# A change to a kernel

A Trainium2 kernel in Tile for eight cores. Each change is traced through the code before it is run; then its result is given, and at the end why.

## The inputs

From the reference program:

~~~python
kernel_name = 'mk_xattn_seq_d2_seqx_r4_65af5c'
~~~

The reference program's inputs, by name, type and shape, before any split over the cores:

~~~text
x: bfloat16 [4, 1024, 256]
ctx_1024: bfloat16 [4, 154, 256]
L0_xattn_Wq1: bfloat16 [256, 256]
L0_xattn_Wkv1: bfloat16 [256, 512]
L0_xattn_Wo1: bfloat16 [256, 256]
L0_xattn_bo1: bfloat16 [256]
L0_xattn_Wq2: bfloat16 [256, 256]
L0_xattn_Wkv2: bfloat16 [256, 512]
L0_xattn_Wo2: bfloat16 [256, 256]
L0_xattn_bo2: bfloat16 [256]
L0_xattn_Wff1: bfloat16 [256, 2048]
L0_xattn_bff1: bfloat16 [2048]
L0_xattn_Wff2: bfloat16 [1024, 256]
L0_xattn_bff2: bfloat16 [256]
L0_xattn_ln1_s: bfloat16 [256]
L0_xattn_ln1_b: bfloat16 [256]
L0_xattn_ln2_s: bfloat16 [256]
L0_xattn_ln2_b: bfloat16 [256]
L0_xattn_ln3_s: bfloat16 [256]
L0_xattn_ln3_b: bfloat16 [256]
L1_xattn_Wq: bfloat16 [256, 256]
L1_xattn_bq: bfloat16 [256]
L1_xattn_Wk: bfloat16 [256, 256]
L1_xattn_bk: bfloat16 [256]
L1_xattn_Wv: bfloat16 [256, 256]
L1_xattn_bv: bfloat16 [256]
~~~

## The kernel

This version passes the check below. Parts that the changes do not touch are left out, as marked.

~~~python
from collections import deque
from concourse import mybir, bass
F32 = mybir.dt.float32
BF = mybir.dt.bfloat16
I32 = mybir.dt.int32
U32 = mybir.dt.uint32
AF = mybir.ActivationFunctionType
ALU = mybir.AluOpType
AX = mybir.AxisListType
ET = mybir.EngineType
EPS = 1e-5
NK = 154
LIMIT = 60.0
def input_shard_spec():
    return {
        "x": (("core_a", "core_b"), None, None),
# ... lines 17 to 93 stand in the diff
    half = pid % 2
    W = lambda n: ins["L0_xattn_" + n]
    L = lambda n: ins["L1_xattn_" + n]
    flow = Flow()
    lead = []
    with (
        tc.sbuf_pool(name="const", bufs=1) as cp,
        tc.sbuf_pool(name="work", bufs=1) as wk,
        tc.sbuf_pool(name="pbuf", bufs=7) as pp,
        tc.psum_pool(name="spool", bufs=2) as sp,
        tc.psum_pool(name="upool", bufs=2) as up,
        tc.psum_pool(name="mpool", bufs=2) as mp,
    ):
        mm = nc.tensor.matmul
        tp = nc.tensor.transpose
        wide = [False]
        turn = [0]
        def ps(dt=F32):
            n = 512 if dt == F32 else 1024
            if wide[0]:
                turn[0] += 1
                if turn[0] % 2:
# ... lines 116 to 192 left out
        def rstd_pow(var, n, tag):
            rs = wk.tile([128, n], F32, name="rs" + tag, tag="rs" + tag, bufs=2)
            ve = wk.tile([128, n], F32, name="ve" + tag, tag="ve" + tag, bufs=2)
            nc.vector.tensor_scalar(ve[:], var, EPS, None, op0=ALU.add)
# ... lines 197 to 203 left out
        def ln1_transpose(i, act=False):
# ... lines 205 to 208 left out
            for k in range(2):
                if act and k:
                    nc.scalar.activation(zT[i][:, k, :], pt[:, k, :], AF.Identity, scale=s1f[:, k : k + 1], bias=b1f[:, k : k + 1])
                else:
                    nc.vector.tensor_scalar(zT[i][:, k, :], pt[:, k, :], s1[:, k : k + 1], b1[:, k : k + 1], op0=ALU.mult, op1=ALU.add)
# ... lines 214 to 219 left out
        def proj_kq0(g):
# ... lines 221 to 223 left out
            flow.made.add(("k", 0, g // 2, g))
        def proj_k(i, gg):
            pk = proj(None, [(wk1p, 2 * gg, i), (wk1p, 2 * gg + 1, i)])
            nc.vector.tensor_copy(kTt[i - 1][gg][:], pk)
            flow.made.add(("k", i, gg))
        def proj_q1(gg):
# ... lines 230 to 232 left out
            flow.made.add(("q1", gg))
        def proj_v(i):
# ... lines 235 to 239 left out
            flow.made.add(("v", i))
        def attn1_items(n, kp_major, ub, done, shift=None):
            c, qs = n // 2, slice(n % 2 * 128, n % 2 * 128 + 128)
            order = [(g, kp) for kp in range(4) for g in range(4)] if kp_major else [(g, kp) for g in range(4) for kp in range(4)]
            utile, left = {}, {g: 4 for g in range(4)}
            span = 4 if kp_major else 2
            todo = []
            def values():
                for g, kp, pt in todo:
                    flow.need(lead[0], ("v", kp))
                    b, a = divmod(g, span)
                    if b not in utile:
                        utile[b] = up.tile([128, 512], F32, name="u", tag="u")
                    u = utile[b][:, 128 * a : 128 * a + 128]
                    for kk in range(2):
                        for j in range(4):
                            mm(
                                u[32 * j : 32 * j + 32, :],
                                lhsT=va[kp][:, kk, 4 * g + j, :],
                                rhs=pt[:, j // 2, j % 2, kk, :],
                                start=left[g] == 4 and kk == 0 and a == 0,
                                stop=left[g] == 1 and kk == 1,
                                skip_group_check=True,
                            )
                    left[g] -= 1
                for g in dict.fromkeys(g for g, _, _ in todo):
                    if g % span == span - 1 and left[g] == 0:
                        gs = list(range(g + 1 - span, g + 1))
                        nc.vector.tensor_copy(ub[:, gs[0] : g + 1, :], utile[g // span][:, 0 : 128 * span].rearrange("p (a n) -> p a n", a=span))
                        done(gs)
                todo.clear()
            def make(g, kp):
                box = {}
                def scores():
                    flow.need(lead[0], ("k", 0, g // 2, g) if kp == 0 else ("k", kp, g // 2))
                    if c == 1:
                        flow.need(lead[0], ("q1", g // 2))
                    st = sp.tile([128, 2, 2, 2, 128], F32, name="s", tag="s")
                    box["s"] = st
                    for kk in range(2):
                        for j in (0, 2, 1, 3):
                            r = slice(64 * (j // 2), 64 * (j // 2) + 64)
                            o = st[:, j // 2, j % 2, kk, :]
                            mm(o, lhsT=kT(kp, g)[r, kk * 128 : (kk + 1) * 128], rhs=qp[c][r, j % 2, g, qs], start=True, stop=shift is None)
                            if shift is not None:
                                mm(o, lhsT=shift[0][:, 4 * g + j, :], rhs=shift[1][:], start=False, stop=True)
# ... lines 286 to 296 stand in the diff
        k2T = cp.tile([128, 4, 160], BF, name="k2T")
        k2r = cp.tile([128, 16, 32], BF, name="k2r")
        k2a = cp.tile([128, 2, 4, 128], BF, name="k2a")
        v2a = cp.tile([128, 16, 32], BF, name="v2a")
        v2r = cp.tile([128, 4, 128], BF, name="v2r")
        tailmask = cp.tile([128, 32], BF, name="tailmask")
        mrow = cp.tile([128, 4, 32], BF, name="mrow")
        m1T = cp.tile([128, 2, 257], BF, name="m1T")
        aL = cp.tile([128, 2, 160], BF, name="aL")
        c0 = cp.tile([128, 160], BF, name="c0")
        vL = cp.tile([128, 2, 256], BF, name="vL")
        wvLT = cp.tile([128, 2, 256], BF, name="wvLT")
        xb1 = cp.tile([128, 4, 256], F32, name="xb1")
        spread = cp.tile([16, 512], BF, name="spread")
        selh = cp.tile([128, 32], BF, name="selh")
        p3s = [cp.tile([128, 160], BF, name=f"p3{t}") for t in range(2)]
        box = {}
        def idle(n):
# ... lines 315 to 321 stand in the diff
            pad(wk2p, wkv2[:, :, 0:256], g)
            g.memset(qp[1][:].bitcast(U32), 0)
            g.memset(k2r[:].bitcast(U32), 0)
            g.memset(k2a[:].bitcast(U32), 0)
            g.memset(v2a[:, :, 16:32], 1.0)
            g.memset(v2r[:], 0.0)
            g.memset(mrow[:], 0.0)
            g.memset(mrow[0:1, :, 0:26], 1.0)
            g.memset(c0[:], 0.0)
        def pool_late():
            g = nc.gpsimd
            for t in range(4):
                g.tensor_tensor(xb1[:, t, :], x_all[:, t, :], bo1[:], op=ALU.add)
            g.memset(spread[:], 1.0)
            g.affine_select(out=spread[:], in_=spread[:], pattern=[[1, 512]], compare_op=ALU.is_ge, fill=0.0, base=0, channel_multiplier=-32)
            g.affine_select(out=spread[:], in_=spread[:], pattern=[[-1, 512]], compare_op=ALU.is_ge, fill=0.0, base=31, channel_multiplier=32)
            g.memset(wq2p[:, :, :, 16:32], 0.0)
            pad(wq2p, wq2[:], g)
            g.memset(selh[:], 1.0)
            g.affine_select(out=selh[:], in_=selh[:], pattern=[[-32, 32]], compare_op=ALU.is_ge, fill=0.0, base=0, channel_multiplier=1)
            g.affine_select(out=selh[:], in_=selh[:], pattern=[[32, 32]], compare_op=ALU.is_ge, fill=0.0, base=31, channel_multiplier=-1)
            for t in range(2):
                g.memset(p3s[t][:, NK:160], 0.0)
        def late_loads():
            for t, ap in ((wo1, W("Wo1")), (wo2, W("Wo2"))):
                nc.gpsimd.memset(t[:], 0.0)
                v = ap.rearrange("(g j i) n -> j i g n", j=4, i=16)
                for j in range(4):
                    nc.sync.dma_start(out=t[32 * j : 32 * j + 16, :, :], in_=v[j])
                if t is wo1:
                    box["s2"], box["b2"] = colvec("s2", W("ln2_s"), nc.sync), colvec("b2", W("ln2_b"), nc.sync)
            box["s3"], box["b3"] = colvec("s3", W("ln3_s"), nc.sync), colvec("b3", W("ln3_b"), nc.sync)
            box["bo2"] = bcast("bo2", W("bo2"))
            box["bff2"] = bcast("bff2", W("bff2"))
            box["wff1"] = wload("wff1", W("Wff1"), 2, 2048, nc.sync)
            box["wff2"] = wload("wff2", W("Wff2"), 8, 256, nc.sync)
            nc.gpsimd.memset(bff1[:], 0.0)
            nc.sync.dma_start(out=bff1[0:1, :], in_=W("bff1")[1024:2048].rearrange("(o n) -> o n", o=1))
            nc.sync.dma_start(out=bff1c[:], in_=W("bff1")[0:1024].rearrange("(k p) -> p k", p=128))
        def ctx_side():
            pt = ps(BF)[:, 0:320].rearrange("p (k n) -> p k n", k=2)
            for k in range(2):
                tp(pt[:, k, 0:128], ctx[:, 0, k * 128 : (k + 1) * 128], ident[:])
                tp(pt[:, k, 128:160], ctx[0:32, 1, k * 128 : (k + 1) * 128], ident[0:32, 0:32])
# ... lines 366 to 372 stand in the diff
                    g = 2 * gg + a
# ... lines 374 to 380 stand in the diff
                nc.gpsimd.tensor_copy(k2a[r, j % 2, :, :], k2T[r, :, 0:128])
            pv = ps()[:, 0:256]
# ... lines 383 to 389 stand in the diff
            mm(pv[:, 256:288], lhsT=mrow[:], rhs=ones[:, 0:32], start=True, stop=True)
            nc.vector.tensor_copy(tailmask[:], pv[:, 256:288])
            v = pv[:, 0:256].rearrange("p (g h d) -> p g h d", g=4, d=16)
            for j in range(4):
                r = slice(32 * j, 32 * j + 32)
# ... lines 395 to 414 stand in the diff
                    mm(pa[:, 160 * f : 160 * f + 160], lhsT=m1T[:, k, f * 128 : (f + 1) * 128], rhs=cT[:, k, :], start=k == 0, stop=k == 1)
            for k in range(2):
# ... lines 417 to 430 stand in the diff
        def norm_max(dst, srcs, n):
            sqs = []
            for ap in srcs:
                m = ap.shape[1]
# ... lines 435 to 446 stand in the diff
                yield from norm_max(mxk[:, i : i + 1], srcs, 256)
            yield from norm_max(mxq[:, 0:1], [kq0[g][:, 1:2, :] for g in range(4)], 256)
# ... lines 449 to 454 stand in the diff
            nc.vector.tensor_reduce(t[:, 1:2], mxq[:], axis=AX.X, op=ALU.max)
            nc.vector.tensor_reduce(t[:, 2:3], mx2[:, 1:5], axis=AX.X, op=ALU.max)
            nc.vector.tensor_tensor(t[:, 3:4], t[:, 0:1], t[:, 1:2], op=ALU.mult)
            nc.vector.tensor_tensor(t[:, 4:5], mx2[:, 0:1], t[:, 2:3], op=ALU.mult)
            ok = wk.tile([128, 2], BF, name="vok", tag="vok")
            nc.vector.tensor_scalar(ok[:], t[:, 3:5], (8.0 * LIMIT) ** 2, None, op0=ALU.is_le)
            pm = ps()
            mm(pm[0:1, 0:2], lhsT=ones[:, 0:1], rhs=ok[:], start=True, stop=True)
# ... lines 463 to 469 stand in the diff
            G, T = us.shape[1], n // 128
            sm = ps()
            for t in range(T):
                for g in range(G):
                    c = 4 * (t * G + g)
                    mm(sm[:, c : c + 4], lhsT=us[:, g, t * 128 : (t + 1) * 128], rhs=ident[:, 16:128:32], start=True, stop=True)
# ... lines 476 to 509 stand in the diff
                mm(po, lhsT=aT[:, g, :], rhs=wo[:, g, :], start=g == 0, stop=g == 3)
            nc.vector.tensor_tensor(xr[:], po, res, op=ALU.add)
        def post(n, aT, sel=None):
            c, t = n // 2, n % 2
            sfx = str(t)
            x1 = wk.tile([128, 256], F32, name="x1", tag="x1" + sfx)
            out_proj(aT[:], wo1, xb1[:, 2 * c + t, :], x1)
            zzT = wk.tile([128, 2, 128], BF, name="zzT", tag="zzT" + sfx, bufs=2)
            yield from layer_norm_T(x1, box["s2"], box["b2"], zzT, sfx)
            x1b = wk.tile([128, 256], F32, name="x1b", tag="x1b" + sfx)
            nc.gpsimd.tensor_tensor(x1b[:], x1[:], box["bo2"][:], op=ALU.add)
            q2 = wk.tile([128, 4, 128], BF, name="q2", tag="q2" + sfx, bufs=2)
            pq = ps().rearrange("p (g n) -> p g n", g=4)
            for g in range(4):
# ... lines 524 to 534 stand in the diff
                    r = slice(32 * (h % 4), 32 * (h % 4) + 32)
                    sx = ps()[:, 0:NK]
                    mm(sx, lhsT=q2[r, h // 4, :], rhs=k2T[r, h // 4, 0:NK], start=True, stop=True)
                    nc.vector.tensor_reduce(m2[:, h : h + 1], sx, axis=AX.X, op=ALU.max, negate=True)
                pt = ps(BF)[0:16, 0:128]
                tp(pt, m2[:], ident[:])
                mT = wk.tile([16, 128], BF, name="mT2", tag="mT2")
                nc.vector.tensor_copy(mT[:], pt)
            last = mT is None
            pr = wk.tile([128, 4, 128], BF, name="pr", tag="pr" + sfx)
            sr = ps().rearrange("p (g n) -> p g n", g=4)
            for g in range(4):
                mm(sr[:, g, :], lhsT=k2r[:, 4 * g : 4 * g + 4, :], rhs=q2[:, g, :], start=True, stop=last)
# ... lines 548 to 554 stand in the diff
                def scores():
                    s = sp.tile([128, 2, 4, 128], F32, name="s", tag="s")
                    bx["s"] = s
                    for a in range(2):
                        g = 2 * gg + a
                        for j in (0, 2, 1, 3):
                            r = slice(64 * (j // 2), 64 * (j // 2) + 64)
                            mm(s[:, j // 2, 2 * a + j % 2, :], lhsT=k2a[r, j % 2, g, :], rhs=q2[r, g, :], start=True, stop=last)
                            if not last:
                                mm(s[:, j // 2, 2 * a + j % 2, :], lhsT=sel[:, 4 * g + j, :], rhs=mT[:], start=False, stop=True)
                def act():
# ... lines 566 to 572 stand in the diff
            for g in range(4):
                mm(u[:, g, :], lhsT=v2r[:, g, :], rhs=pr[:, g, :], start=g == 0, stop=True, skip_group_check=True)
            for g in range(4):
# ... lines 576 to 582 stand in the diff
            out_proj(aT2[:], wo2, x1b[:], x2)
            zzT = wk.tile([128, 2, 128], BF, name="zzT", tag="zzT" + sfx, bufs=2)
            yield from layer_norm_T(x2, box["s3"], box["b3"], zzT, sfx)
            x2b = wk.tile([128, 256], F32, name="x2b", tag="x2b" + sfx)
            nc.gpsimd.tensor_tensor(x2b[:], x2[:], box["bff2"][:], op=ALU.add)
            hT = wk.tile([128, 8, 128], BF, name="hT", tag="hT" + sfx, bufs=2)
            def make_ff(fp):
                bx = {}
                def scores():
                    pf = sp.tile([128, 2, 4, 128], F32, name="s", tag="s")
                    bx["s"] = pf
                    for w, off in ((0, 1024), (1, 0)):
                        for i in range(2):
                            col = off + (2 * fp + i) * 128
                            if w == 0:
                                mm(pf[:, w, i, :], lhsT=bff1[:, col - 1024 : col - 896], rhs=ones[:, 0:128], start=True, stop=False)
                            for k in range(2):
                                mm(pf[:, w, i, :], lhsT=box["wff1"][:, k, col : col + 128], rhs=zzT[:, k, :], start=w == 1 and k == 0, stop=k == 1)
                def act():
                    th = wk.tile([128, 2, 128], BF, name="th", tag="th" + sfx, bufs=2)
                    nc.scalar.activation(th[:], bx["s"][:, 0, 0:2, :], AF.Tanh, scale=0.851)
                    bx["th"] = th
                def after():
                    a = wk.tile([128, 2, 128], BF, name="ga", tag="ga" + sfx, bufs=2)
                    nc.vector.scalar_tensor_tensor(a[:], bx["th"][:], 1.0, bx["s"][:, 0, 0:2, :], op0=ALU.add, op1=ALU.mult)
# ... lines 608 to 617 stand in the diff
            for f in range(8):
# ... lines 619 to 631 stand in the diff
            for k in range(2):
                mm(s, lhsT=x3T[:, k * 128 : (k + 1) * 128], rhs=aL[:, k, 0:NK], start=False, stop=k == 1)
            nm = wk.tile([128, 1], F32, name="nm", tag="nm" + sfx)
            nc.vector.tensor_reduce(nm[:], s, axis=AX.X, op=ALU.max, negate=True)
            p3 = p3s[t]
            sm = wk.tile([128, 1], F32, name="sm", tag="sm" + sfx)
# ... lines 638 to 656 stand in the diff
        b1f = cp.tile([128, 2], F32, name="b1f")
        def finish_groups(n):
            count = [0]
# ... lines 660 to 671 stand in the diff
            def stats(i):
# ... lines 673 to 721 stand in the diff
            nc.vector.memset(mhalf[:], -0.5)
            nc.gpsimd.memset(wq1p[:, :, :, 16:32], 0.0)
            nc.gpsimd.affine_select(out=ident[:], in_=ones[:, 0:128], pattern=[[-1, 128]], compare_op=ALU.is_equal, fill=0.0, base=0, channel_multiplier=1)
            nc.vector.memset(wk1p[:, :, :, 16:32], 0.0)
            nc.gpsimd.memset(qp[0][:].bitcast(U32), 0)
            nc.vector.memset(va[0][:, :, :, 16:32], 1.0)
            pad(wq1p, wq1[:], nc.gpsimd)
            nc.gpsimd.tensor_copy(s1f[:], s1[:])
            nc.gpsimd.tensor_copy(b1f[:], b1[:])
            for i in range(1, 4):
                nc.gpsimd.memset(va[i][:, :, :, 16:32], 1.0)
            wide[0] = True
            warm = ps()
            for _ in range(26):
                mm(warm[:, 0:256], lhsT=ones[:, 0:128], rhs=ones[:], start=True, stop=True)
            ln1_stats(0)
            sd = wk.tile([128, 2], F32, name="sd", tag="sd")
            nc.scalar.activation(sd[:], mv1[:, 0:2, 1], AF.Sqrt, bias=epsc[:])
            dummy = wk.tile([128, 1], F32, name="dummy", tag="dummy")
            nc.scalar.activation(dummy[:], epsc[:], AF.Exp)
            rs0 = wk.tile([128, 2], F32, name="rsq", tag="rsq")
            pad(wk1p, wkv1[:, :, 0:256], nc.vector)
            nc.vector.reciprocal(rs0[:], sd[:])
            ln1_apply(0, nc.vector, rs0)
            ln1_transpose(0, act=True)
            idle(4)
            pk = proj(None, [(wk1p, 0, 0), (wq1p, 0, 0)])
            idle(10)
            nc.vector.tensor_copy(kq0[0][:, 0, :], pk[:, 0, :])
            nc.scalar.copy(kq0[0][:, 1, :], pk[:, 1, :])
            pad_q(0, [0])
            flow.made.add(("k", 0, 0, 0))
            wide[0] = False
            lead.append(flow.add(first(), rank=0))
            items = [it for pair in zip(*(attn1_items(n, True, ub[n], finish_groups(n)) for n in range(2))) for it in pair]
            ahead = items[1].scores
            def second():
                ahead()
                proj_kq0(1)
# ... lines 761 to 776 stand in the diff
            sel = cp.tile([16, 16, 128], BF, name="sel")
            nc.gpsimd.memset(sel[:], 1.0)
            nc.gpsimd.affine_select(out=sel[:], in_=sel[:], pattern=[[-1, 16], [0, 128]], compare_op=ALU.is_equal, fill=0.0, base=0, channel_multiplier=1)
            for n in range(4):
                c, qs = n // 2, slice(n % 2 * 128, n % 2 * 128 + 128)
                m1 = wk.tile([128, 16], BF, name="m1", tag="m1")
                for h in range(16):
                    r = slice(32 * (h % 4), 32 * (h % 4) + 32)
                    s = sp.tile([128, 4, 256], F32, name="s", tag="s")
                    for i in range(4):
                        mm(s[:, i, :], lhsT=qT(c, h // 4)[r, qs], rhs=kT(i, h // 4)[r, :], start=True, stop=True)
                    nc.vector.tensor_reduce(m1[:, h : h + 1], s[:].rearrange("p a n -> p (a n)"), axis=AX.X, op=ALU.max, negate=True)
                pt = ps(BF)[0:16, 0:128]
                tp(pt, m1[:], ident[:])
                mT = wk.tile([16, 128], BF, name="mT", tag="mT")
                nc.vector.tensor_copy(mT[:], pt)
                for it in attn1_items(n, False, ub[n], lambda gs: None, (sel, mT)):
                    it.scores()
                    it.act()
                    it.after()
                for _ in normalize(ub[n][:], aT[n][:], 128):
                    pass
                for _ in post(n, aT[n], sel):
                    pass
        ov = outs[0].rearrange("b s f -> (b s) f").rearrange("(r p t) f -> p r t f", r=8, p=128)
        with tc.collective(replica_groups=[list(range(8))], shared_outs=[every[:]], sems=2) as cc:
# ... lines 803 to 809 left out
~~~

## The check

Each version is built for the chip and then run in the instruction-level simulator with its race detector on. The run must end, and the outputs must be finite and agree with the reference within bounds. A version can fail by a data race, a semaphore race, a deadlock, NaN or inf, wrong values, a read of memory that it has not written, or a refusal by the build. The simulator fills memory that was never written with NaN and refuses most reads of bytes that still belong to an earlier tile. Tile gives a tile its slot at its first write; tiles of one tag take their slots in the order in which the code first writes them, while other ready work may be reordered; a deadlock over slots is found when the kernel is built. The race detector takes semaphore waits and drains, with what follows from them, as order. Queue order serves between TensorE's matmuls and transposes, except in the row-tile case below; on another engine it does not order a compute instruction's write after an earlier compute instruction's read, whatever the distance. It also counts as data races, when nothing orders them, two engines on one PSUM bank and 32-partition quadrant, reads included; two matmuls from different row tiles of one tiling mode into one bank and quadrant; and two Pool instructions in which different Q7 cores both read or both write the same 16 partitions, the cores being counted from each operand's start partition. A wait on an engine's compute instruction covers its earlier compute instructions. Most reads of SBUF or PSUM bytes last written under another tensor's name are refused, padding included.

## Change 1, to the kernel above

~~~diff
--- before.py
+++ after.py
@@ -17,77 +17,111 @@
         "ctx_1024": (("core_a", "core_b"), None, None),
     }
 class Item:
-    def __init__(self, scores, act, after, cost):
-        self.scores, self.act, self.after, self.cost, self.done = scores, act, after, cost, False
+    def __init__(self, scores, act, after, pe=0.26, cost=0.905, after_pe=None, after_dve=0.0):
+        self.scores, self.act, self.after = scores, act, after
+        self.pe, self.cost, self.after_pe, self.after_dve = pe, cost, after_pe, after_dve
+        self.stream = None
 class Flow:
+    SEM, SWITCH = 0.1, 0.11
     def __init__(self):
-        self.now, self.credit = 0.0, 0.0
+        self.pe = self.act = self.dve = 0.0
         self.streams, self.extra = [], deque()
-        self.immediate = False
+        self.slots = deque([0.0, 0.0], maxlen=2)
+        self.banks = deque([0.0, 0.0], maxlen=2)
+        self.mode = None
         self.made = set()
+        self.immediate = self.last = False
+    def add(self, gen, rank=1, delay=0.0):
+        s = [gen, self.pe + delay, rank]
+        self.streams.append(s)
+        return s
+    def use_pe(self, dt, after, mode):
+        start = max(self.pe, after) + (self.SWITCH if mode != self.mode else 0.0)
+        self.mode = mode
+        self.pe = start + dt
+        return self.pe + self.SEM
+    def step(self, s):
+        try:
+            y = next(s[0])
+        except StopIteration:
+            self.streams.remove(s)
+            return
+        if isinstance(y, list):
+            self.extra.extend(y)
+            y[-1].stream = s
+            s[1] = float("inf")
+            return
+        pe, act, dve, lat = y
+        t = s[1]
+        if pe:
+            t = self.use_pe(pe, max(t, self.banks[0]), "m")
+        if act:
+            self.act = max(self.act, t) + act
+            t = self.act + self.SEM
+        if dve:
+            self.dve = max(self.dve, t) + dve
+            t = self.dve + self.SEM
+        if pe:
+            self.banks.append(t)
+        s[1] = t + lat
     def need(self, stream, *what):
         while not self.made.issuperset(what):
-            if self.step(stream) is None:
-                raise AssertionError(what)
-    def add(self, gen, delay=0.0, rank=1):
-        s = [gen, self.now + delay, rank]
-        self.streams.append(s)
-        return s
-    def step(self, s):
-        try:
-            pe, delay = next(s[0])
-        except StopIteration:
-            self.streams.remove(s)
-            return 0.0
-        s[1] = self.now + delay
-        return pe
-    def fill(self, dt):
-        self.credit = min(self.credit + 0.45 * dt, 0.9)
-        before = self.credit
-        for s in sorted(self.streams, key=lambda s: s[2]):
-            if s in self.streams and s[1] <= self.now and self.credit > 0.1:
-                self.credit -= 1.23 * self.step(s)
-        if before - self.credit < 0.13:
-            self.idle(2)
-            self.credit -= 0.13
-    def attend(self, items):
-        items = deque(items)
-        def take():
-            it = self.extra.popleft() if self.extra and items else (items.popleft() if items else None)
-            if it is not None:
-                it.scores()
-            return it
-        ahead = [take(), take()]
-        while ahead[0] is not None:
-            it = ahead.pop(0)
-            it.act()
-            ahead.append(take())
+            self.step(stream)
+    def issue(self, it):
+        it.scores()
+        t = self.use_pe(it.pe, self.slots[0], "s")
+        it.act()
+        self.act = max(self.act, t) + it.cost
+        end = self.act + self.SEM
+        if it.after_pe is None:
             it.after()
-            it.done = True
-            self.now += it.cost
-            self.fill(it.cost)
-    def drain(self):
-        while self.streams or self.extra:
-            while self.extra:
-                it = self.extra.popleft()
-                it.scores()
-                it.act()
-                it.after()
-                it.done = True
-            if self.streams:
-                s = min(self.streams, key=lambda s: s[1])
-                self.now = max(self.now, s[1])
-                self.now += 0.2 * self.step(s)
+            if it.after_dve:
+                self.dve = max(self.dve, end) + it.after_dve
+                end = self.dve + self.SEM
+            self.slots.append(end)
+        else:
+            self.slots.append(end)
+            self.pending.append((end, it))
+        if it.stream is not None:
+            it.stream[1] = end
+    def run(self, items=()):
+        items, self.pending = deque(items), deque()
+        while items or self.extra or self.pending or self.streams:
+            if not items and not self.pending and not self.last:
+                self.last = True
+                self.tail()
+            now = self.pe + 0.02
+            choice = []
+            if items or self.extra:
+                q = self.extra if self.extra else items
+                choice.append((self.slots[0], 0, lambda: self.issue(q.popleft())))
+            if self.pending:
+                choice.append((self.pending[0][0], 1, self.finish))
+            for s in self.streams:
+                if s[1] < float("inf"):
+                    choice.append((s[1], 2 + s[2], lambda s=s: self.step(s)))
+            ready = [c for c in choice if c[0] <= now]
+            if ready:
+                min(ready, key=lambda c: (c[1], c[0]))[2]()
+                continue
+            t = min(c[0] for c in choice)
+            if t - self.pe > 0.3:
+                self.idle(int((t - self.pe) / 0.135))
+            self.pe = max(self.pe, t)
+    def finish(self):
+        end, it = self.pending.popleft()
+        if it.after():
+            t = self.use_pe(it.after_pe, end, "v")
+            if it.after_dve:
+                self.dve = max(self.dve, t) + it.after_dve
     def request(self, *its):
         if self.immediate:
             for it in its:
                 it.scores()
                 it.act()
                 it.after()
-            return
-        self.extra.extend(its)
-        while not its[-1].done:
-            yield 0.0, 0.3
+        else:
+            yield list(its)
 def kernel(tc, ins, outs):
     nc = tc.nc
     pid = nc.sync.partition_id()
@@ -286,11 +320,14 @@
                 def act():
                     p = pp.tile([128, 2, 2, 2, 128], BF, name="p", tag="p")
                     nc.scalar.activation(p[:], box["s"][:], AF.Exp, scale=0.125)
-                    todo.append((g, kp, p))
+                    box["p"] = p
                 def after():
-                    if len(todo) == 2:
-                        values()
-                return Item(scores, act, after, 0.9)
+                    todo.append((g, kp, box["p"]))
+                    if len(todo) < 2:
+                        return False
+                    values()
+                    return True
+                return Item(scores, act, after, after_pe=0.26, after_dve=0.35 if kp == 3 and g % span == span - 1 else 0.0)
             return [make(g, kp) for g, kp in order]
         cT = cp.tile([128, 2, 160], BF, name="cT")
         cTr = cp.tile([128, 2, 4, 32], BF, name="cTr")
@@ -315,7 +352,10 @@
             d = ps()
             for _ in range(n):
                 mm(d[:, 0:256], lhsT=ones[:, 0:128], rhs=ones[:], start=True, stop=True)
-        flow.idle = idle
+        def tail():
+            wide[0] = True
+            flow.banks = deque([0.0] * 4, maxlen=4)
+        flow.idle, flow.tail = idle, tail
         def pool_fills():
             g = nc.gpsimd
             g.memset(wk2p[:, :, :, 16:32], 0.0)
@@ -366,7 +406,7 @@
             nc.vector.tensor_copy(cT[:], pt)
             for j in range(4):
                 nc.gpsimd.tensor_copy(cTr[:, :, j, :], cT[:, :, 128:160])
-            yield 0.2, 1.0
+            yield 0.3, 0, 0.4, 0
             for gg in range(2):
                 pk = ps()[:, 0:320].rearrange("p (a n) -> p a n", a=2)
                 for a in range(2):
@@ -374,7 +414,7 @@
                     for k in range(2):
                         mm(pk[:, a, :], lhsT=wk2p[:, k, 4 * g : 4 * g + 4, :], rhs=cT[:, k, :], start=k == 0, stop=k == 1)
                 nc.vector.tensor_copy(k2T[:, 2 * gg : 2 * gg + 2, :], pk)
-                yield 0.3, 1.0
+                yield 0.33, 0, 0.4, 0
             for j in range(4):
                 r = slice(32 * j, 32 * j + 32)
                 nc.gpsimd.tensor_copy(k2r[r, j:16:4, :], k2T[r, :, 128:160])
@@ -383,7 +423,7 @@
             for k in range(2):
                 mm(pv, lhsT=cT[:, k, 0:128], rhs=wkv2[:, k, 256:512], start=k == 0, stop=k == 1)
             nc.vector.tensor_copy(v2a[:, :, 0:16], pv.rearrange("p (h d) -> p h d", d=16))
-            yield 0.3, 1.0
+            yield 0.27, 0, 0.33, 0.6
             pv = ps()
             for k in range(2):
                 mm(pv[:, 0:256], lhsT=cTr[:, k, :, :], rhs=wkv2[:, k, 256:512], start=k == 0, stop=k == 1)
@@ -395,20 +435,20 @@
                 nc.vector.tensor_copy(v2r[r, :, 32 * j : 32 * j + 16], v[r, :, j, :])
                 for g in range(4):
                     nc.gpsimd.tensor_copy(v2r[r, g, 32 * j + 16 : 32 * j + 32], tailmask[r, 0:16])
-            yield 0.4, 1.0
+            yield 0.4, 0, 0.65, 1.0
             flow.made.add("ctx2")
             for f in range(2):
                 pm = ps()
                 for g in range(2):
                     mm(pm[:, 0:257], lhsT=wkL[:, g, f * 128 : (f + 1) * 128], rhs=wqL[:, g, :], start=g == 0, stop=g == 1)
                 nc.vector.tensor_copy(m1T[:, f, :], pm[:, 0:257])
-                yield 0.3, 1.0
+                yield 0.27, 0, 0.33, 0
             pt = ps(BF)[:, 0:512].rearrange("p (k n) -> p k n", k=2)
             for k in range(2):
                 for g in range(2):
                     tp(pt[:, k, g * 128 : (g + 1) * 128], wvL[:, g, k * 128 : (k + 1) * 128], ident[:])
             nc.vector.tensor_copy(wvLT[:], pt)
-            yield 0.3, 1.0
+            yield 0.3, 0, 0.33, 0
             pa = ps()
             for f in range(2):
                 for k in range(2):
@@ -417,14 +457,14 @@
                 mm(pa[0:1, 320:480], lhsT=m1T[:, k, 256:257], rhs=cT[:, k, :], start=k == 0, stop=k == 1)
             nc.vector.tensor_copy(aL[:], pa[:, 0:320].rearrange("p (f n) -> p f n", f=2))
             nc.vector.tensor_copy(c0[0:1, :], pa[0:1, 320:480])
-            yield 0.4, 1.0
+            yield 0.5, 0, 0.65, 0
             pv = ps().rearrange("p (i n) -> p i n", i=2)
             for i, n in ((0, 128), (1, 32)):
                 for k in range(2):
                     mm(pv[0:n, i, :], lhsT=cT[:, k, i * 128 : i * 128 + n], rhs=wvLT[:, k, :], start=k == 0, stop=k == 1)
             for i, n in ((0, 128), (1, 32)):
                 nc.vector.tensor_tensor(vL[0:n, i, :], pv[0:n, i, :], bv[0:n, :], op=ALU.add)
-            yield 0.4, 1.0
+            yield 0.55, 0, 0.7, 0
         mxk = cp.tile([128, 4], F32, name="mxk")
         mxq = cp.tile([128, 2], F32, name="mxq")
         mx2 = cp.tile([128, 8], F32, name="mx2")
@@ -435,12 +475,12 @@
                 sq = wk.tile([128, m, n], BF, name="sq", tag=f"sq{m}_{n}", bufs=5 - m if m < 4 else 2)
                 nc.vector.tensor_tensor(sq[:], ap, ap, op=ALU.mult)
                 sqs += [sq[:, a, :] for a in range(m)]
-            yield 0.0, 1.2
+            yield 0, 0, 0.8, 0
             pm = ps()[:, 0:n]
             for g in range(4):
                 mm(pm[32 * g : 32 * g + 32, :], lhsT=selh[:], rhs=sqs[g], start=True, stop=True)
             nc.vector.tensor_reduce(dst, pm, axis=AX.X, op=ALU.max)
-            yield 0.35, 0.0
+            yield 0.25, 0, 0.3, 0
         def guard1():
             for i in range(4):
                 srcs = [kq0[g][:, 0:1, :] for g in range(4)] if i == 0 else [kTt[i - 1][gg][:] for gg in range(2)]
@@ -449,6 +489,12 @@
             yield from norm_max(mxq[:, 1:2], [q1t[gg][:] for gg in range(2)], 256)
             yield from norm_max(mx2[:, 0:1], [k2T[:]], 160)
         flag = cp.tile([1, 2], I32, name="flag")
+        bounds = [0]
+        def counted(gen):
+            yield from gen
+            bounds[0] += 1
+            if bounds[0] == 5:
+                yield from verdict()
         def verdict():
             t = wk.tile([128, 8], F32, name="vd", tag="vd")
             nc.vector.tensor_reduce(t[:, 0:1], mxk[:], axis=AX.X, op=ALU.max)
@@ -463,7 +509,7 @@
             nok = wk.tile([1, 2], F32, name="nok", tag="nok")
             nc.vector.tensor_copy(nok[:], pm[0:1, 0:2])
             nc.vector.tensor_scalar(flag[:, 0:1], nok[:, 0:1], nok[:, 1:2], None, op0=ALU.add)
-            yield 0.1, 1.0
+            yield 0.1, 0, 0.2, 0
         o_all = cp.tile([128, 4, 256], BF, name="o_all")
         every = cp.tile([128, 8, 4, 256], BF, name="every")
         def normalize(us, aT, n):
@@ -476,34 +522,34 @@
             rc = wk.tile([128, T, 4 * G], BF, name="rc", tag=f"rc{G}{T}", bufs=3)
             with nc.allow_low_precision(reason="softmax normalizer in bf16"):
                 nc.vector.reciprocal(rc[:], sm[:, 0 : 4 * T * G].rearrange("p (t h) -> p t h", t=T))
-            yield 0.1, 0.6
+            yield 0.08, 0, 0.17, 0
             pr = ps(BF)
             for t in range(T):
                 tp(pr[0 : 4 * G, t * 128 : (t + 1) * 128], rc[:, t, :], ident[:])
             rT = wk.tile([4 * G, n], BF, name="rT", tag=f"rT{G}{n}", bufs=3)
             nc.vector.tensor_copy(rT[:], pr[0 : 4 * G, 0:n])
-            yield 0.1, 0.6
+            yield 0.1, 0, 0.2, 0
             rb = ps()
             for g in range(G):
                 mm(rb[:, g * n : (g + 1) * n], lhsT=spread[0 : 4 * G, g * 128 : (g + 1) * 128], rhs=rT[:], start=True, stop=True)
             nc.vector.tensor_tensor(aT, us, rb[:, 0 : G * n].rearrange("p (g n) -> p g n", g=G), op=ALU.mult)
-            yield 0.2, 0.9
+            yield 0.07 * G, 0, 0.15 * G, 0
         def layer_norm_T(xr, s, b, zzT, sfx):
             mv = wk.tile([128, 2], F32, name="mv", tag="mv" + sfx, bufs=2)
             st = wk.tile([128, 6], F32, name="st", tag="st", bufs=4)
             nc.vector.bn_stats(st[:], xr[:])
             nc.vector.bn_aggr(mv[:], st[:])
             rs = rstd_pow(mv[:, 1:2], 1, "l" + sfx)
-            yield 0.43, 2.2
+            yield 0.53, 0, 0.85, 0.75
             zz = wk.tile([128, 256], BF, name="zz", tag="zz" + sfx, bufs=2)
             nc.vector.tensor_scalar(zz[:], xr[:], mv[:, 0:1], rs[:], op0=ALU.subtract, op1=ALU.mult)
-            yield 0.0, 0.4
+            yield 0, 0, 0.33, 0
             pt = ps(BF)
             for k in range(2):
                 tp(pt[:, k * 128 : (k + 1) * 128], zz[:, k * 128 : (k + 1) * 128], ident[:])
             for k in range(2):
                 nc.vector.tensor_scalar(zzT[:, k, :], pt[:, k * 128 : (k + 1) * 128], s[:, k : k + 1], b[:, k : k + 1], op0=ALU.mult, op1=ALU.add)
-            yield 0.1, 0.8
+            yield 0.15, 0, 0.53, 0
         def out_proj(aT, wo, res, xr):
             po = ps()[:, 0:256]
             for g in range(4):
@@ -524,11 +570,11 @@
                 for k in range(2):
                     mm(pq[:, g, :], lhsT=wq2p[:, k, 4 * g : 4 * g + 4, :], rhs=zzT[:, k, :], start=k == 0, stop=k == 1)
             nc.vector.tensor_copy(q2[:], pq)
-            yield 0.43, 1.0
+            yield 0.53, 0, 0.6, 0
             mT = None
             flow.need(lead[0], "ctx2")
             if sel is None:
-                flow.add(norm_max(mx2[:, 1 + 2 * c + t : 2 + 2 * c + t], [q2[:]], 128), 0.5, rank=2)
+                flow.add(counted(norm_max(mx2[:, 1 + n : 2 + n], [q2[:]], 128)), rank=3)
             else:
                 m2 = wk.tile([128, 16], BF, name="m2", tag="m2")
                 for h in range(16):
@@ -548,7 +594,7 @@
                 if not last:
                     mm(sr[:, g, :], lhsT=spread[:, g * 128 : (g + 1) * 128], rhs=mT[:], start=False, stop=True)
             nc.scalar.activation(pr[:], sr, AF.Exp, scale=0.125)
-            yield 0.25, 0.0
+            yield 0.27, 0.48, 0, 0
             p2 = []
             def make(gg):
                 bx = {}
@@ -566,7 +612,7 @@
                     p = pp.tile([128, 2, 4, 128], BF, name="p", tag="p")
                     nc.scalar.activation(p[:], bx["s"][:], AF.Exp, scale=0.125)
                     p2.append(p)
-                return Item(scores, act, lambda: None, 0.9)
+                return Item(scores, act, lambda: None)
             yield from flow.request(make(0), make(1))
             us = wk.tile([128, 4, 128], BF, name="us2", tag="us2" + sfx, bufs=2)
             u = ps().rearrange("p (g n) -> p g n", g=4)
@@ -576,7 +622,7 @@
                 for j in range(4):
                     mm(u[32 * j : 32 * j + 32, g, :], lhsT=v2a[:, 4 * g + j, :], rhs=p2[g // 2][:, j // 2, 2 * (g % 2) + j % 2, :], start=False, stop=True, skip_group_check=True)
             nc.vector.tensor_copy(us[:], u)
-            yield 0.7, 1.0
+            yield 0.55, 0, 0.6, 0
             aT2 = wk.tile([128, 4, 128], BF, name="aT2", tag="aT2" + sfx)
             yield from normalize(us[:], aT2[:], 128)
             x2 = wk.tile([128, 256], F32, name="x2", tag="x2" + sfx)
@@ -608,10 +654,9 @@
                     for i in range(2):
                         f = 2 * fp + i
                         nc.vector.scalar_tensor_tensor(hT[:, f, :], bx["s"][:, 1, i, :], bff1c[:, f : f + 1], a[:, i, :], op0=ALU.add, op1=ALU.mult)
-                return Item(scores, act, after, 0.5)
+                return Item(scores, act, after, pe=0.66, cost=0.265, after_dve=0.87)
             for fp in range(4):
                 yield from flow.request(make_ff(fp))
-                yield 0.0, 0.6
             x3 = wk.tile([128, 256], F32, name="x3", tag="x3" + sfx)
             x3b = wk.tile([128, 256], BF, name="x3b", tag="x3b" + sfx)
             pf = ps()[:, 0:256]
@@ -619,13 +664,13 @@
                 mm(pf, lhsT=hT[:, f, :], rhs=box["wff2"][:, f, :], start=f == 0, stop=f == 7)
             nc.vector.scalar_tensor_tensor(x3b[:], pf, 0.5, x2b[:], op0=ALU.mult, op1=ALU.add)
             nc.vector.scalar_tensor_tensor(x3[:], pf, 0.5, x2b[:], op0=ALU.mult, op1=ALU.add)
-            yield 0.85, 1.0
+            yield 1.05, 0, 0.67, 0
             pt = ps(BF)[:, 0:256]
             for k in range(2):
                 tp(pt[:, k * 128 : (k + 1) * 128], x3b[:, k * 128 : (k + 1) * 128], ident[:])
             x3T = wk.tile([128, 256], BF, name="x3T", tag="x3T" + sfx)
             nc.vector.tensor_copy(x3T[:], pt)
-            yield 0.1, 0.7
+            yield 0.15, 0, 0.33, 0
             flow.need(lead[0], "ctx")
             s = ps()[:, 0:NK]
             mm(s, lhsT=ones[:, 0:128], rhs=c0[:, 0:NK], start=True, stop=False)
@@ -638,19 +683,19 @@
             nc.scalar.activation(p3[:, 0:NK], s, AF.Exp, bias=nm[:], accum_out=sm[:])
             ri = wk.tile([128, 1], F32, name="ri", tag="ri" + sfx)
             nc.vector.reciprocal(ri[:], sm[:])
-            yield 0.25, 1.2
+            yield 0.25, 0.4, 0.35, 0.2
             pt2 = ps(BF)
             tp(pt2[:, 0:128], p3[:, 0:128], ident[:])
             tp(pt2[0:32, 128:256], p3[:, 128:160], ident[:])
             p3T = wk.tile([128, 256], BF, name="p3T", tag="p3T" + sfx)
             nc.vector.tensor_copy(p3T[:, 0:128], pt2[:, 0:128])
             nc.vector.tensor_copy(p3T[0:32, 128:256], pt2[0:32, 128:256])
-            yield 0.15, 0.8
+            yield 0.15, 0, 0.28, 0
             pf2 = ps()[:, 0:256]
             mm(pf2, lhsT=p3T[:, 0:128], rhs=vL[:, 0, :], start=True, stop=False)
             mm(pf2, lhsT=p3T[0:32, 128:256], rhs=vL[0:32, 1, :], start=False, stop=True)
             nc.vector.scalar_tensor_tensor(o_all[:, 2 * c + t, :], pf2, ri[:], x3[:], op0=ALU.mult, op1=ALU.add)
-            yield 0.2, 0.6
+            yield 0.27, 0, 0.34, 0
         ub = [cp.tile([128, 4, 128], BF, name=f"ub{n}") for n in range(4)]
         aT = [cp.tile([128, 4, 128], BF, name=f"aT{n}") for n in range(4)]
         s1f = cp.tile([128, 2], F32, name="s1f")
@@ -660,12 +705,12 @@
             def after(gs):
                 us, dst = ub[n][:, gs[0] : gs[-1] + 1, :], aT[n][:, gs[0] : gs[-1] + 1, :]
                 def run():
-                    yield 0.0, 0.6
+                    yield 0, 0, 0, 0.9
                     yield from normalize(us, dst, 128)
                     count[0] += len(gs)
                     if count[0] == 4:
-                        flow.add(post(n, aT[n]))
-                flow.add(run())
+                        flow.add(post(n, aT[n]), rank=1 + 0.1 * n)
+                flow.add(run(), rank=1)
             return after
         rs = {}
         def first():
@@ -673,49 +718,46 @@
                 ln1_stats(i)
                 rs[i] = rstd_pow(mv1[:, 2 * i : 2 * i + 2, 1], 2, f"p{i}")
             proj_kq0(2)
-            idle(8)
-            yield 0.43, 0.0
+            yield 0.53, 0, 1.15, 0
             ln1_apply(1, nc.vector, rs[1])
+            yield 0, 0, 0.53, 0
             ln1_transpose(1)
-            idle(4)
-            yield 0.3, 0.0
+            yield 0.15, 0, 0.65, 0
             proj_kq0(3)
-            yield 0.43, 0.0
+            yield 0.53, 0, 1.15, 0
             stats(2)
-            yield 0.6, 0.0
+            yield 0, 0, 0.95, 0.8
             proj_k(1, 0)
-            yield 0.43, 0.0
+            yield 0.53, 0, 0.6, 0
             proj_k(1, 1)
             ln1_apply(2, nc.vector, rs[2])
-            yield 0.43, 0.0
+            yield 0.53, 0, 1.15, 0
             proj_v(1)
             stats(3)
-            yield 0.43, 0.0
+            yield 0.53, 0, 1.5, 0.8
             ln1_transpose(2)
             pool_fills()
-            yield 0.3, 0.0
+            yield 0.15, 0, 0.65, 0
             ln1_apply(3, nc.vector, rs[3])
-            yield 0.4, 0.0
+            yield 0, 0, 0.53, 0
             ln1_transpose(3)
-            yield 0.3, 0.0
+            yield 0.15, 0, 0.65, 0
             for i in range(2, 4):
                 proj_k(i, 0)
-                yield 0.43, 0.0
+                yield 0.53, 0, 0.6, 0
                 proj_k(i, 1)
-                yield 0.43, 0.0
+                yield 0.53, 0, 0.6, 0
                 proj_v(i)
-                yield 0.43, 0.0
-                if i == 2:
-                    yield 0.6, 0.0
+                yield 0.53, 0, 0.6, 0
             pool_late()
             late_loads()
-            yield 0.0, 0.0
+            yield 0, 0, 0, 0
             for gg in range(2):
                 proj_q1(gg)
-                yield 0.43, 0.0
+                yield 0.53, 0, 1.4, 0
             yield from ctx_side()
             flow.made.add("ctx")
-            yield 0.0, 0.0
+            yield 0, 0, 0, 0
         with tc.manual_schedule(engines={ET.PE, ET.Activation, ET.DVE, ET.Pool}):
             nc.vector.memset(ones[:], 1.0)
             nc.vector.memset(epsc[:], EPS)
@@ -761,16 +803,16 @@
                 proj_v(0)
                 ln1_stats(1)
                 rs[1] = rstd_pow(mv1[:, 2:4, 1], 2, "p1")
-                idle(6)
+                flow.pe += 1.0
+                flow.dve += 2.8
             items[1].scores = second
-            flow.add(guard1(), 28.0, rank=2)
+            flow.add(counted(guard1()), rank=3, delay=28.0)
             for n in range(2, 4):
                 items += attn1_items(n, False, ub[n], finish_groups(n))
-            flow.attend(items)
-            wide[0] = True
-            flow.drain()
-            flow.add(verdict())
-            flow.drain()
+            flow.pe = flow.act = 9.3
+            flow.dve = 9.6
+            flow.run(items)
+            assert bounds[0] == 5
         count = nc.values_load(flag[0:1, 0:1], min_val=0, max_val=256)
         with tc.If(count < 256):
             flow.immediate = True
~~~

### Trace

1. The diff in order.
   - `Item` and `Flow` are rewritten: PE, ACT and DVE clocks, `slots`, `banks`, `pending`.
   - `attn1_items`: `todo.append` moves from `act` to `after`, which now returns a bool.
   - `tail()` sets `wide[0]`.
   - All printed yields become 4-tuples.
   - `counted` runs `verdict` after five bounds.
   - The `mx2` column becomes `1 + n`.
   - Posts get rank `1 + 0.1 * n`.
   - `first()` loses its `idle` calls; one yield is added and one removed.
   - `run(items)` replaces attend and drain.
   - No tile shape, pool or tag changes. What changes is the order of emission under `manual_schedule`.

2. Protocol. `step` unpacks `pe, act, dve, lat = y`, or takes a list from `request`. Every yield in the diff has four entries, and `request` yields `list(its)`. The stream is parked at infinity, and `issue` sets `it.stream[1] = end` on the last item of the list. In `run`, `choice` is non-empty while anything is left, because a parked stream implies an entry in `extra`. The lambda over `q` is called within the same trip. With `immediate` set, the function yields nothing and the fallback's `post` proceeds. This closes.

3. Values and `u`. For n=0 and n=1 the zip gives items 0, 1, 2, 3...; item 0 is (n0, g0, kp0) and item 2 is (n0, g1, kp0). Finishes are FIFO in `pending`, so `todo` of n0 gets 0, then 2, and `values()` runs. The first matmul into b=0 has `left[0]==4`, `kk==0`, `a==0`, so `start` is true. All four row quadrants get it, one per j. g1 has a=1 and does not clear. Each n has 16 items, so pairs come out even, and the last pair of n0 (items 28, 30) triggers the copy of the bank. Two `u` slots serve n0 and n1. n2 first writes `u` after the copy of n0 has been emitted, since `pending` is FIFO. n2 and n3 then use two spans each, in sequence. This closes.

4. Does `tail()` open `wide` too early? It runs only when `items` and `pending` are both empty, so every `values()` and `u` copy is already emitted. Cross-attention items left in `extra` have `after_pe is None` and in PSUM use only the "s" tag. Whatever pool `ps` borrows from (the lines are left out), no attention accumulator is still open. This closes.

5. `guard1` reads `kTt`, `q1t` and `k2T` with no `need`. Added while `flow.pe` is 0, it becomes ready at modelled 28, while items only start at 9.3. Can it be emitted before its producers? The clock by hand:
   - Item 1 adds 1.0 to PE and 2.8 to DVE. Lead steps are forced at items 6, 8 and 16; item 16 forces `proj_k(2, 0)` and PE reaches about 29.5.
   - Guard's i=0 multiply is emitted near 31.5, after `proj_k(2, 1)` near 30.4. Its matmul comes near 33.3, behind two issues, two finishes and the lead step `proj_v(2)`.
   - `proj_k(3, 0)` is emitted near 34.7, guard's i=1 multiply near 35.7, `proj_k(3, 1)` near 36.7, `proj_v(3)` near 38.5.
   - Guard's i=1 matmul is emitted only near 39.5, and its i=2 multiply comes after 40.

6. PE is nearly full in that stretch: 0.37 for scores and about 0.19 for values per 0.905, plus 0.64 per lead step. Priority is issue, finish, lead, guard, so a guard round takes about 4 there. The lead then emits `pool_late` near 40, q1(0) directly and q1(1) about 2 to 3 later, and both `k2T` halves by the high forties. Guard still has i=2, i=3 and q0 before q1, and q1 before `k2T`. At 3 per round that puts q1 near 50 and `k2T` near 53. Item 32 also forces q1(0) through `need`. The margin is small for `k2T`, but the order comes out right on this estimate.

7. `normalize` reads `spread`, and `post` reads `xb1`, `wo1`, `box["s2"]` and `wq2p`. All come from `pool_late` and `late_loads`, a lead step ready when `proj_v(3)` ends near 40. The group of n0 finishes after item 30, around 43, plus a delay of 0.9. `post` calls `flow.need(lead[0], "ctx2")` before `k2r`, and "ctx" before `c0`. This closes.

8. Slot order. "p" has 7 slots. Attention holds about one in `todo`, two pending and one new; posts 0 and 1 may hold two each, released in the step after their second item ends. Four plus four would be eight only if both pairs coincide with an issue. An eighth write would wait on a `values` or `u` matmul that the PE reaches unless a score tile depending on that exp stands before it. With two "s" slots, at least one more score can pass. The risk remains, but no printed sequence makes it certain.

9. `x1b`, `x2b` and `x3` have one slot per t, so posts 0 and 2 share them. Post 2 starts about 16 items after post 0, and post 0 has the better rank. The longest hold, `x2b` over four feed-forward requests, is near 10, less than the lag. `sq4_128` has two slots; a third concurrent bound would need post 0's bound to starve until post 2 reaches q2, yet once the lead ends the PE has gaps.

10. Verdict. `bounds[0]` reaches five after `guard1` and the four q2 bounds, so `mxk`, both `mxq` columns and `mx2[:, 0:5]` are written before it reads them. `1 + n` equals `1 + 2*c + t`. `flag` is written before `run` returns, and the assertion holds.

11. PSUM. Each `ps` tile is written and read within one step, so no tile stays open over a yield. `idle` writes a tile nobody reads, and TensorE keeps the order of its own writes, except in the row-tile case, which `idle`'s matmuls over all 128 rows do not meet. Tile's dependencies cover the cross-engine cases, so removing the `idle` calls removes no wait.

12. Weighing. No printed line gives a certain fault. The riskiest access is guard's read of `q1t` and `k2T`; it is held back by `rank=3` under `choice.append((s[1], 2 + s[2], ...` on a nearly full PE. Next comes a slot cycle on "p" or a one-slot post tag. The forecast is a pass, with those two as the open risks.

Verdict before the run: it passes the check (chance of passing: 66 in 100).

### Result

The version read memory that it had not written, or went out of bounds.

~~~text
concourse.bass_interp.WorkerFailure: Worker process crashed during simulation: 1 (exit code 1), 2 (exit code 1), 3 (exit code 1), 4 (exit code 1), 5 (exit code 1), 6 (exit code 1), 7 (exit code 1), 8 (exit code 1)
Worker 1 raised RuntimeError: Attempt to read data for sbuf tensor selh_196 (id: 70) accessed memory that's uninitialized
(The other workers' errors are in this exception's `raised`, and on stderr.)
~~~

## Trying a fix

All eight workers read `selh_196` unwritten. Only the matmul in `norm_max` with `lhsT=selh[:]` reads it; `pool_late()` fills it, a lead step after `proj_v(3)`. `guard1` waits for a modelled time only. Before, `now` started at 0 and gained 0.9 per item, so 28 fell near item 31. Now `flow.pe = flow.act = 9.3` starts the clock while `delay=28.0` still counts from 0, so 28 falls near item 16. The trace's clock puts guard's first matmul near 33.3 and `pool_late` near 40, but step 5 checks only the projections. A repair must order the guard after `selh`, `q1t` and `k2T`; adding it at the end of `first()` does all three. `normalize` trusts the clock for `spread` likewise, so it gets a token.

~~~diff
--- before.py
+++ after.py
@@ -707,4 +707,5 @@
                 def run():
                     yield 0, 0, 0, 0.9
+                    flow.need(lead[0], "late")
                     yield from normalize(us, dst, 128)
                     count[0] += len(gs)
@@ -752,4 +753,5 @@
             pool_late()
             late_loads()
+            flow.made.add("late")
             yield 0, 0, 0, 0
             for gg in range(2):
@@ -758,4 +760,5 @@
             yield from ctx_side()
             flow.made.add("ctx")
+            flow.add(counted(guard1()), rank=3)
             yield 0, 0, 0, 0
         with tc.manual_schedule(engines={ET.PE, ET.Activation, ET.DVE, ET.Pool}):
@@ -807,5 +810,4 @@
                 flow.dve += 2.8
             items[1].scores = second
-            flow.add(counted(guard1()), rank=3, delay=28.0)
             for n in range(2, 4):
                 items += attn1_items(n, False, ub[n], finish_groups(n))
~~~

The guard now enters `streams` only after every lead product it reads is emitted, and `run` cannot end before it, so `bounds[0]` still reaches 5. The bounds of the posts already follow `ctx2`, hence `selh`. The new token does nothing when the lead is ahead. No tile is added. The guard now overlaps more of the posts, with separate `sq` tags apart from their `sq4_128`. The open risk is a slot cycle on "p" or a post tag in the new order of emission. Chance of passing: 79 in 100.

The patched version passed the check.

The pass confirms that the guard ran too early. The patch cures that, with more order than needed: its first pass needs only the `kq0` tiles and `selh`, yet waits for all of `ctx_side`. No run tested the token alone, nor the patched version on a chip. `in_=selh[:]` in `pool_late` also reads the tensor. `spread` did not rest on the clock: `flow.need(lead[0], ("q1", g // 2))` of item 32 ordered it.

## Why change 1 failed

The message gives the rule: a matmul's read of bytes not yet written is refused. Before the change, lead steps up to `pool_late` cost about 8.9 credit, gained at 0.405 an item; with 0.13 more for each item without a step, that puts it at roughly `now` 22, before the guard. On a chip a bound would come from whatever SBUF held, so the guard's flag could not be trusted (not run).

The trace in hindsight. Step 5 asked whether guard could outrun "its producers" but listed only `kTt`, `q1t` and `k2T`. It never asked who writes the stationary operand, although `g.memset(selh[:], 1.0)` stands in the printed `pool_late`.

Step 10 repeats the omission: it checks that the bounds are written before `verdict`, not that their inputs exist. Step 12 named guard the riskiest reader but for the wrong tensors, and took `rank=3` for a barrier, though rank only chooses among ready work.

Step 7 wrote "This closes" for `spread` on a difference of a few modelled units. Its conclusion holds for a firmer reason. Item 32 can be issued at the same modelled end at which item 30 can finish, and issuing has the better priority, so its `need` steps the lead past `pool_late` before the first `normalize` stream is added. The `"late"` lines of the patched version state that order outright; `guard1` had no such item in front of it.

To carry over. When a change replaces the clock that decides emission order, list every operand of each delayed stream, constants such as `selh` included, and find for each either a `need` or a writer emitted earlier; a delay kept from the old clock, or a rank, gives no such order.
